# A change to a kernel

A Trainium2 kernel in raw Bass. Each change is traced through the code before it is run; then its result is given, and at the end why.

## The inputs

From the reference program:

~~~python
kernel_name = 'mk_seq_postln_d2_jaxref_r4_20e1a7'
~~~

The reference program's inputs, by name, type and shape:

~~~text
L0_attn_x: float32 [16, 512, 256]
L0_attn_conv_w: float32 [256, 4]
L0_attn_wq: float32 [256, 128]
L0_attn_wkg: float32 [256, 128]
L0_attn_wv: float32 [256, 256]
L0_attn_wg: float32 [256, 256]
L0_attn_bg: float32 [256]
L0_attn_wout: float32 [256, 256]
L0_attn_aug_balance: float32 [128]
L0_ffn_w_g: float32 [8, 256]
L0_ffn_c_fc: float32 [8, 256, 1024]
L0_ffn_c_proj: float32 [8, 1024, 256]
L1_attn_ln1_g: float32 [256]
L1_attn_ln1_b: float32 [256]
L1_attn_ln2_g: float32 [256]
L1_attn_ln2_b: float32 [256]
L1_attn_rms_in_w: float32 [256]
L1_attn_Wq: float32 [256, 256]
L1_attn_Wk: float32 [256, 256]
L1_attn_Wv: float32 [256, 512]
L1_attn_conv_q_w: float32 [256, 4]
L1_attn_conv_k_w: float32 [256, 4]
L1_attn_conv_v_w: float32 [512, 4]
L1_attn_Wa: float32 [256, 4]
L1_attn_dt_bias: float32 [4]
L1_attn_A_log: float32 [4]
L1_attn_Wb: float32 [256, 4]
L1_attn_Wg: float32 [256, 512]
L1_attn_o_norm_w: float32 [128]
L1_attn_Wo: float32 [512, 256]
L1_attn_W2: float32 [256, 256]
L1_attn_b2: float32 [256]
L1_ffn_fc1_A: float32 [64, 256, 64]
L1_ffn_fc1_B: float32 [64, 64, 1024]
L1_ffn_fc2_A: float32 [64, 1024, 64]
L1_ffn_fc2_B: float32 [64, 64, 256]
L1_ffn_fc1_logits: float32 [64]
L1_ffn_fc2_logits: float32 [64]
~~~

## The kernel

This version passes the check below. Parts that the changes do not touch are left out, as marked.

~~~python
from contextlib import ExitStack
import concourse.bass as bass
from concourse import mybir
F32 = mybir.dt.float32
I32 = mybir.dt.int32
U32 = mybir.dt.uint32
ALU = mybir.AluOpType
ACT = mybir.ActivationFunctionType
AX_X = mybir.AxisListType.X
P = 128
B, L, D = 16, 512, 256
NTOK = B * L
# ... lines 13 to 18 left out
MB = 256
NBLK = (NTOK * TOPK + EXPERTS * (MB - 1)) // MB
SLOTS = NBLK * MB
BLK = 512
# ... lines 23 to 51 left out
        ins = nc.vector.bn_stats(stats[:, t, :], z[:, t, :])
# ... lines 53 to 55 left out
        ins = nc.vector.bn_aggr(agg[:, t, :], stats[:, t, :])
# ... lines 57 to 60 left out
        ins = nc.vector.tensor_scalar(out[:, t, :], z[:, t, :], agg[:, t, 0:1], rstd[:, t:t + 1],
                                      ALU.subtract, ALU.mult)
# ... lines 63 to 71 left out
def route(nc, logits, slot_token, expert_of, get_at, weight, logits1, a1, b1, logits2, a2, b2, w1_out, w2_out):
# ... lines 73 to 76 left out
    with ExitStack() as ctx:
# ... lines 78 to 81 left out
        before = sb("before", [P, P])
# ... lines 83 to 126 left out
        with nc.Block() as block:
            @block.sync
            def _(sp):
# ... lines 130 to 134 left out
                def primitives(row, base, src_a, src_b, used, landed):
                    with sp.Fori(0, KT // DEEP) as t:
                        for u in range(DEEP):
                            for half in range(2):
                                k = sp.value_load(idx[row:row + 1, bass.ds(t * (2 * DEEP) + 2 * u + half, 1)], min_val=0, max_val=PRIM - 1)
                                rows = slice(half * RANK, (half + 1) * RANK)
                                if half == 0:
# ... lines 142 to 166 left out
            def _(act):
# ... lines 168 to 172 left out
                for n, landed, scaled, used in ((0, in1, scaled1, used1), (1, in2, scaled2, used2)):
# ... lines 174 to 178 left out
                    for m in range(4):
                        dst = w1s[:, m // 2, (m % 2) * 512:(m % 2) * 512 + 512] if n == 0 else \
                            w2s[:, 2 * m:2 * m + 2, :].rearrange("p a d -> p (a d)")
                        nc.scalar.copy(dst, acc[m][:]).then_inc(acc_out, 1)
            @block.tensor
            def _(pe):
                mm = nc.tensor.matmul
                def count(k):
                    pe.wait_ge(picked, k + 1)
                    pe.wait_ge(cst, 5)
                    flat = oh[k][:].rearrange("p t e -> p (t e)")
                    mm(p_before[k][:], before[:], flat, start=True, stop=True)
                    mm(p_total[k][:], ones[:, 0:P], flat, start=True, stop=True).then_inc(counted, 1)
# ... lines 192 to 213 left out
                for n, row in ((0, 0), (1, ROW2)):
                    for half in range(2):
                        ins = mm(acc[n][half * 64:half * 64 + 64, 0:KT], one[row:row + 1, :], ew[row:row + 1, half:SEL:2], start=True, stop=True)
# ... lines 217 to 223 left out
                for g in range(2 * NT // RING):
# ... lines 225 to 228 left out
                    elif g >= 7:
# ... lines 230 to 234 left out
            def _(dve):
# ... lines 236 to 270 left out
                flat = lambda x: x.rearrange("p e t -> p (e t)")
                dve.wait_ge(counted, 2)
                for k in range(2):
                    link(v.tensor_copy(total[k][:], p_total[k][:].rearrange("p (t e) -> p e t", e=EXPERTS)))
                    link(v.tensor_tensor_scan(flat(upto[:]), flat(nottile0[:]), flat(total[k][:]), 0.0, ALU.mult, ALU.add))
# ... lines 276 to 320 left out
def experts_mlp(nc, x_rows, slot_token, expert_of, w_in, w_out, out_rows):
    RT = MB // P
    J = FT // 2
    with ExitStack() as ctx:
        sb, ps, sem = opener(nc, ctx, "moe")
        two = lambda name, shape: [sb(f"{name}{i}", shape) for i in range(2)]
        ident = sb("ident", [P, P])
# ... lines 328 to 335 left out
        tp_ps = ps("tp", [P, DT, MB])
# ... lines 337 to 350 left out
        with nc.Block() as block:
# ... lines 352 to 368 left out
            def _(pool):
# ... lines 370 to 377 left out
                identity_tile(nc, pool, ident, id0, id1)
# ... lines 379 to 382 left out
                def step(n, u, h, one=True, second=True, third=True):
# ... lines 384 to 386 left out
                    dst = out_rows[bass.ds(n * MB, MB), :].rearrange("(t p) d -> p t d", p=P)
                    pool.wait_ge(o_ready, n + 1)
                    pool.dma_start(dst, osb[:]).then_inc(o_stored, 16)
# ... lines 390 to 394 left out
            def _(pe):
                def turn(n):
                    pe.wait_ge(x_in, n * (16 * RT) + 16 * RT)
                    for c in range(DT):
                        for t in range(RT):
                            ins = nc.tensor.transpose(tp_ps[:, c, t * P:(t + 1) * P], xin[t][:, c * P:(c + 1) * P], ident[:])
# ... lines 401 to 434 left out
            def _(act):
# ... lines 436 to 441 left out
                def turned(n):
                    act.wait_ge(x_turned, n + 1)
                    nc.scalar.copy(xT[:], tp_ps[:]).then_inc(xT_ready, 1)
# ... lines 445 to 469 left out
def mlp(nc, x_rows, w_in, w_out, out_rows, experts, blocks, gated_norm):
    RT = BLK // P
    with ExitStack() as ctx:
        sb, ps, sem = opener(nc, ctx, "ffn" if gated_norm else "moe")
        ident = sb("ident", [P, P])
# ... lines 475 to 482 left out
        tp_ps = [ps(f"tp{n}", [P, BLK]) for n in range(DT)]
# ... lines 484 to 502 left out
        with nc.Block() as block:
# ... lines 504 to 528 left out
            def _(pool):
                identity_tile(nc, pool, ident, id0, id1)
# ... lines 531 to 534 left out
                with pool.Fori(0, n_blocks) as n:
                    dst = out_rows[bass.ds(n * BLK, BLK), :].rearrange("(t p) d -> p t d", p=P)
# ... lines 537 to 544 left out
                    pool.dma_start(dst, osb[:]).then_inc(o_stored, 16)
# ... lines 546 to 548 left out
            def _(pe):
                def turn(n):
                    pe.wait_ge(x_in, n * 16 + 16)
                    pe.wait_ge(xT_ready, 2 * n + 1)
                    for c in range(DT):
                        for t in range(RT):
                            ins = nc.tensor.transpose(tp_ps[c][:, t * P:(t + 1) * P], xin[:, t, c * P:(c + 1) * P], ident[:])
# ... lines 556 to 586 left out
            def _(act):
                act.nop().then_inc(o_ready, 2)
                act.wait_ge(x_turned, 1)
                for c in range(DT):
                    nc.scalar.copy(xT[:, c, :], tp_ps[c][:]).then_inc(xT_ready, 1)
                with act.Fori(0, n_blocks) as n:
# ... lines 593 to 603 left out
                    for c in range(DT):
                        nc.scalar.copy(xT[:, c, :], tp_ps[c][:]).then_inc(xT_ready, 1)
# ... lines 606 to 632 left out
def linear_attention(nc, x_rows, xT_rows, conv_w, wq, wkg, wv, wg, bg, wout, aug_bal, w_gate, x1_rows, logits_out):
    with ExitStack() as ctx:
        sb, ps, sem = opener(nc, ctx, "gla")
        two = lambda name, shape: [sb(f"{name}{i}", shape) for i in range(2)]
        ident = sb("ident", [P, P])
# ... lines 638 to 688 left out
            def wait(name, n):
                assert 1 <= n <= per[name], name
                eng.wait_ge(s[name], b * per[name] + n)
            def done(name, n, ins):
                ins.then_inc(s[name], 1)
                wait(name, n)
            return wait, done
        flat = lambda x: x.rearrange("p a b -> p (a b)")
# ... lines 697 to 707 left out
        with nc.Block() as block:
            @block.sync
            def _(sp):
                for tile, src in ((cw, conv_w.rearrange("(t p) k -> p t k", p=P)), (wq_s, wq.rearrange("(t p) n -> p t n", p=P)),
                                  (wkg_s, wkg.rearrange("(t p) n -> p t n", p=P)), (wout_s, wout.rearrange("(t p) n -> p t n", p=P)),
                                  (wgate_s, w_gate.rearrange("(t p) n -> p t n", p=P))):
                    sp.dma_start(tile[:], src).then_inc(w_in, 16)
# ... lines 715 to 718 left out
                def load_x(b, u):
                    src = xT_rows[bass.ds(b * D, D), :].rearrange("(t p) l -> p t l", p=P)
                    sp.dma_start(xp[u][:, :, 3:3 + L], src).then_inc(x_in[u], 16)
                def load_res(b):
                    src = x_rows[bass.ds(b * L, L), :].rearrange("(t p) d -> p t d", p=P)
                    sp.dma_start(xres[:], src).then_inc(xres_in, 16)
# ... lines 725 to 742 left out
            def _(pool):
                cst = Chain(pool, pool_step)
                identity_tile(nc, pool, ident, id0, id1)
# ... lines 746 to 755 left out
                for half in range(2):
                    part = causal[rows(half), :].rearrange("p (h i) -> p h i", h=GH)
# ... lines 758 to 764 left out
                with pool.Fori(0, B) as b:
                    wait, _ = waiter(pool, b)
                    dst = x1_rows[bass.ds(b * L, L), :].rearrange("(t p) d -> p t d", p=P)
# ... lines 768 to 776 left out
                    pool.dma_start(dst, x1[:]).then_inc(x1_stored, 16)
# ... lines 778 to 785 left out
            def _(dve):
# ... lines 787 to 793 left out
                setup(v.memset(flat(Ab[:]), 0.0))
# ... lines 795 to 811 left out
                def gates(b):
# ... lines 813 to 816 left out
                    Chain(dve, gate_step, b)(v.tensor_tensor_scan(flat(G[:]), flat(notstart[:]), g[:], 0.0, ALU.mult, ALU.add))
# ... lines 818 to 828 left out
                def products(part, b, u):
                    wait, done = waiter(dve, b)
                    if part == 0:
                        wait("q", 1)
                        wait("E", 1)
                        done("qt", 1, tt(qt[:], flat(eR[:]), qs[:], ALU.mult))
                        wait("E", 2)
                        done("qhat", 1, tt(qhat[u][:], flat(eG[:]), qs[:], ALU.mult))
# ... lines 837 to 839 left out
                        done("aw", 1, tt(aw[:], qs[:], flat(k_[:]), ALU.mult))
# ... lines 841 to 852 left out
                def masked(t, b, u):
# ... lines 854 to 861 left out
                    elif t < TT - 1:
                        done("kvr", t + 1, tt(flat(kvm[:]), pKV[:], flat(blockmask[:]), ALU.mult))
# ... lines 864 to 874 left out
                def head_norm(part, b, u):
# ... lines 876 to 881 left out
                    elif part == 1:
# ... lines 883 to 886 left out
                    elif part == 2:
# ... lines 888 to 893 left out
                def tail(part, b):
                    wait, done = waiter(dve, b)
                    if part == 0:
                        dve.wait_ge(xres_in, b * 16 + 16)
                        for h in range(2):
                            wait("y", h + 1)
                            done("z", h + 1, tt(flat(z[:, 2 * h:2 * h + 2, :]), (pV, pW)[h][:], flat(xres[:, 2 * h:2 * h + 2, :]), ALU.add))
                        row_spread(nc, Chain(dve, tail_step, b * 2), z, stats, agg, var, TT, s["lnvar"], hold)
                    elif part == 1:
# ... lines 903 to 964 left out
            def _(act):
                a_op, copy = nc.scalar.activation, nc.scalar.copy
                def silu(b, u):
# ... lines 968 to 971 left out
                    done("xc", 1, a_op(flat(xc[:]), flat(yc[:]), ACT.Silu))
# ... lines 973 to 979 left out
                def squares(b, u):
                    wait, done = waiter(act, b)
                    wait("om", 1)
                    done("sq", 1, a_op(flat(sq[:]), flat(o[u][:]), ACT.Square))
                def exponents(part, b, u):
                    wait, done = waiter(act, b)
                    if part == 0:
                        wait("gg", 1)
                        done("ek", 1, a_op(ab[:], g[:], ACT.Exp))
                        done("k", 1, a_op(flat(k_[:]), ab[:], ACT.Copy, scale=-1.0, bias=1.0))
                        wait("D", 1)
                        done("E", 1, a_op(flat(eR[:]), flat(eR[:]), ACT.Exp))
                        done("E", 2, a_op(flat(eG[:]), flat(G[:]), ACT.Exp))
                        wait("D", 2)
                        done("E", 3, a_op(flat(khat[:]), flat(khat[:]), ACT.Exp))
# ... lines 995 to 1006 left out
                def values(t, b, u):
                    wait, done = waiter(act, b)
                    wait("vg", t + 1)
                    done("v", t + 1, copy(vg[u][:, t, :], (pV, pW)[t % 2][:]))
                def keys(b, u):
                    wait, done = waiter(act, b)
                    wait("kdp", 1)
                    for c in range(2):
                        done("kd", c + 1, copy(kd[u][rows(c), :, c, :], pA[rows(c), :].rearrange("p (t k) -> p t k", t=TT)))
                def turned(b, ps_name, name, dst):
                    wait, done = waiter(act, b)
                    wait(ps_name, 1)
                    for c in range(DT):
                        done(name, c + 1, copy(dst[:, c, :], (pA, pB)[c][:]))
# ... lines 1021 to 1024 left out
                def own(b, u):
                    wait, done = waiter(act, b)
                    wait("av", 1)
                    done("sig", 1, a_op(flat(sig[u][:]), flat(sig[u][:]), ACT.Tanh, scale=0.5))
# ... lines 1029 to 1063 left out
            def _(pe):
                mm, tp = nc.tensor.matmul, nc.tensor.transpose
# ... lines 1066 to 1082 left out
                def values(t, b):
# ... lines 1084 to 1086 left out
                    elif later(b, 1):
# ... lines 1088 to 1092 left out
                def scores(t, b, u):
# ... lines 1094 to 1099 left out
                    elif later(b, 0):
# ... lines 1101 to 1116 left out
                def outputs(t, b, u):
# ... lines 1118 to 1123 left out
                    elif later(b, 0):
# ... lines 1125 to 1134 left out
                def turn(src, name):
                    for c in range(DT):
                        for t in range(TT):
                            ins = tp((pA, pB)[c][:, t * P:(t + 1) * P], src[:, t, c * P:(c + 1) * P], ident[:])
                    mark(name, ins)
                def keys(b):
# ... lines 1141 to 1145 left out
                    for t in range(TT):
                        ins = tp(pA[:, t * P:(t + 1) * P], khat[:, 2 * t:2 * t + 2, :].rearrange("p c l -> p (c l)"), ident[:])
# ... lines 1148 to 1157 left out
                def tail(part, b, free):
# ... lines 1159 to 1169 left out
                    elif part == 1:
# ... lines 1171 to 1180 left out
                    elif part == 2:
# ... lines 1182 to 1231 left out
DH, KD, VD = 4, 64, 128
# ... lines 1233 to 1239 left out
def delta_rule(nc, x1_rows, slots_out, get_at, weight, ln1_g, ln1_b, rms_w, wq, wk, wv, conv_q, conv_k, conv_v, wa, dt_bias, a_log, wb, wg,
               o_norm, wo, ln2_g, ln2_b, w2, b2, x2_rows, hT_rows, blocks_out, blocks_in, x3_rows):
    with ExitStack() as ctx:
# ... lines 1243 to 1248 left out
        ident = sb("ident", [P, P])
# ... lines 1250 to 1266 left out
        got = [[sb(f"got{u}_{k}", [P, D]) for k in range(TOPK)] for u in range(TT)]
        ix = [sb(f"ix{u}", [P, TOPK], U32) for u in range(TT)]
        fz, xn, x2 = sb("fz", [P, TT, D]), sb("xn", [P, TT, D]), sb("x2", [P, TT, D])
        scr = sb("scr", [P, HV])
        sq = sb("sq", [P, TT, 2 * HK])
        ss = sb("ss", [P, TT])
        hT, hTg, h2T = sb("hT", [P, DT, L]), sb("hTg", [P, DT, L]), sb("h2T", [P, DT, L])
        y = sb("y", [P, 4, L])
        qk = sb("qk", [P, TT, 2, DH, KD])
        kb = sb("kb", [P, TT, DH, KD])
        kc = sb("kc", [P, 2, DH, KD])
        vn = sb("vn", [P, TT, DH, VD])
        v0, v1 = sb("v0", [P, 2, DH, VD]), two("v1_", [P, 2, DH, VD])
        gt = sb("gt", [P, TT, HV])
        XT0, XT1 = sb("XT0", [P, 6, 2 * P]), two("XT1_", [P, 6, 2 * P])
        t1, zr, z2, bt, sp_, a_, am = (sb(n, [P, TT, DH]) for n in ("t1", "zr", "z2", "bt", "sp", "a", "am"))
        ssq = sb("ssq", [P, 32])
        DT_, QD, U = ([sb(f"{n}{i}", [P, DH, P]) for i in range(k)] for n, k in (("DT", 2), ("QD", TT), ("U", TT)))
        Y = [sb(f"Y{i}", [P, DH, HP]) for i in range(2)]
        gam, gbn = two("gam", [P, 2, TT, DH]), two("gbn", [P, TT, DH])
        kd = sb("kd", [P, TT, DH, KD])
        R, QSe, dl = sb("R", [P, DH, VD]), sb("QSe", [P, DH, VD]), sb("dl", [P, DH, VD])
        S = sb("S", [P, H2, 2, VD])
        ov = sb("ov", [P, G])
        orr = sb("orr", [P, G])
        n1, xa, x3 = (sb(n, [P, TT, D]) for n in ("n1", "xa", "x3"))
        stats, agg, var, rstd = ([sb(f"{n}{i}", [P, TT] + w) for i in range(2)]
                                 for n, w in (("stats", [6]), ("agg", [2]), ("var", []), ("rstd", [])))
        o = sb("o", [P, TT, HV])
        bank = [ps(f"bank{n}", [P, 512]) for n in range(8)]
# ... lines 1297 to 1302 stand in the diff
                   gp=TT, gt=TT, aB=TT, DT=TT, kk=TT, na=TT, qd=TT, kd=TT, gs=1, gx=1, gb=1, rst=TT,
                   z=INV, T=MERGED, ut=INV, U=INV, y=INV, Ye=INV, Uf=TT, vmade=2, S=TT + 1, ks=TT, R=TT, qse=TT, dl=TT, de=TT, su=TT,
                   op=TT, o=TT, osq=TT, ov=1, orr=1, og=DH, oT=DH, oTe=DH, en=2, xe=2, tl_var=2, tl_rstd=2, n2=1, xa=1, n2T=2,
                   h2T=2, y2=2, yb=2, ge=1, x3=1)
        s = {n: sem("s_" + n) for n in per}
        w_in, aprep = sem("w_in"), sem("aprep")
        x1_in, got_in, got_used, ix_ready, gather = (sem(n) for n in "x1_in got_in got_used ix_ready gather".split())
        xn_stored, hT_stored, x2_in, hTg_in, x3_stored = (sem(n) for n in "xn_stored hT_stored x2_in hTg_in x3_stored".split())
        n_out, w_blk, v_out, t_in, base_step = (sem(n) for n in "n_out w_blk v_out t_in base_step".split())
        mix_step, ln_step, aff_step, cv_step, l2_step, soft_step, qk_step, gate_step, tail_step, last_step, res_step = (
            sem(n + "_step") for n in "mix ln aff cv l2 soft qk gate tail last res".split())
        id0, id1, cst, ready = sem("id0"), sem("id1"), sem("cst"), sem("ready")
        def waiter(eng, b):
            def wait(name, n):
                assert 1 <= n <= per[name], name
                eng.wait_ge(s[name], b * per[name] + n)
            def done(name, n, ins):
                ins.then_inc(s[name], 1)
                wait(name, n)
            return wait, done
        flat = lambda x: x.rearrange("p a b -> p (a b)")
        heads = lambda x: x.rearrange("p (h n) -> p h n", h=DH)
        later = lambda b, n: not isinstance(b, int) or b > n
        tokens = lambda t: slice(t * P, (t + 1) * P)
        half_tokens = lambda t: slice((t % 2) * P, (t % 2 + 1) * P)
        x_of = lambda t, u: XT0 if t < 2 else XT1[u]
        rows_of = lambda lv: slice(0, P) if lv < LEVELS - 1 else slice(HP, P)
        v_of = lambda t, u: (v0 if t < 2 else v1[u])[:, t % 2, :, :]
        def starts(period):
            period(-2, 0, ln=True)
            period(-1, 1, front=True, ln=True)
            period(0, 0, here=True, front=True, ln=True)
            period(1, 1, here=True, front=True, ln=True, past=True)
        def ends(period):
            period(B - 2, 0, here=True, front=True, past=True, end=True)
# ... lines 1338 to 1340 left out
        def loop(eng, period):
            starts(period)
            with eng.Fori(0, (B - 4) // 2) as i:
                for u in range(2):
                    period(i * 2 + 2 + u, u, here=True, front=True, ln=True, past=True, end=True)
            ends(period)
        with nc.Block() as block:
            @block.sync
            def _(sp):
# ... lines 1350 to 1354 left out
                for dst, src in ((wqkv[:, :, 0:HK], chan(wq)), (wqkv[:, :, HK:2 * HK], chan(wk)), (wqkv[:, :, 2 * HK:], chan(wv)),
# ... lines 1356 to 1359 left out
                    sp.dma_start(dst, src).then_inc(w_in, 16)
                with nc.allow_non_contiguous_dma(reason="a few hundred channel scales"):
                    for dst, src in ((rw[:], col(rms_w)), (g2[:], col(ln2_g)), (bb2[:], col(ln2_b)), (onw[:], col(o_norm))):
                        sp.dma_start(dst, src).then_inc(w_in, 16)
# ... lines 1364 to 1383 left out
                def period(b, u, here=False, front=False, ln=False, past=False, end=False):
                    if ln and later(b, -2):
                        src = by_row(x1_rows, b + 2)
                        sp.wait_ge(s["hT_ps"], b + 2)
                        sp.dma_start(fz[:], src).then_inc(x1_in, 16)
                    if here:
                        send_blocks(0, b)
                    if here:
                        return_blocks(0, b)
                        src = by_part(hT_rows, b)
# ... lines 1394 to 1396 left out
                        sp.dma_start(hTg[:], src).then_inc(hTg_in, 16)
                    if ln:
                        dst = by_row(x2_rows, b + 2)
                        sp.wait_ge(s["xn"], b + 3)
                        sp.dma_start(dst, xn[:]).then_inc(xn_stored, 16)
                    if here:
                        send_blocks(1, b)
                    if end:
                        dst = by_row(x3_rows, b - 2)
                        sp.wait_ge(s["x3"], b - 1)
                        sp.dma_start(dst, x3[:]).then_inc(x3_stored, 16)
                    if here:
                        return_blocks(1, b)
                        src = by_row(x2_rows, b)
# ... lines 1411 to 1413 left out
                        sp.dma_start(x2[:], src).then_inc(x2_in, 16)
                    if ln:
                        dst = by_part(hT_rows, b + 2)
                        sp.wait_ge(s["hT"], b * 2 + 6)
                        sp.dma_start(dst, hT[:]).then_inc(hT_stored, 16)
# ... lines 1419 to 1421 left out
            def _(pool):
# ... lines 1423 to 1435 left out
                identity_tile(nc, pool, ident, id0, id1)
                pool.wait_ge(id1, 1)
                def constants():
# ... lines 1439 to 1444 left out
                    for lv in range(BASE, LEVELS - 1):
                        half, blocks = 1 << lv, P // (2 << lv)
                        m = level[:, lv - BASE, :].rearrange("p (m n) -> p m n", n=half)
                        link(nc.gpsimd.affine_select(out=m, in_=m, compare_op=ALU.is_ge, fill=0.0, base=-half,
                                                     pattern=[[-2 * half, blocks], [0, half]], channel_multiplier=1))
                        link(nc.gpsimd.affine_select(out=m, in_=m, compare_op=ALU.is_gt, fill=0.0, base=2 * half,
                                                     pattern=[[2 * half, blocks], [0, half]], channel_multiplier=-1))
# ... lines 1452 to 1458 left out
                    nc.gpsimd.tensor_copy(id4[:], ident[:].unsqueeze(1).broadcast_to([P, DH, P])).then_inc(ready, 1)
                def power(b, src, out, gate, gate_n, name, width):
                    wait, _ = waiter(pool, b)
                    wait(gate, gate_n)
                    nc.gpsimd.tensor_tensor(out, src, mhalf[:, 0:width], ALU.pow).then_inc(s[name], 1)
# ... lines 1464 to 1477 left out
                def period(b, u, here=False, front=False, ln=False, past=False, end=False):
# ... lines 1479 to 1490 left out
                    if front:
# ... lines 1492 to 1504 left out
            def _(dve):
                v = nc.vector
                tt, stt, ts = v.tensor_tensor, v.scalar_tensor_tensor, v.tensor_scalar
                def weights_ready():
# ... lines 1509 to 1512 left out
                    wo_link(ts(flat(wo_s[:]), flat(wo_s[:]), onw[:, 0:1], None, ALU.mult))
# ... lines 1514 to 1558 left out
                def conv(n, b):
# ... lines 1560 to 1562 left out
                    for d in range(1, 4):
                        ins = stt(y[:, n % 4, d:L], bank[FRONT[n % 2]][:, 0:L - d], cw[:, n, 3 - d:4 - d], y[:, n % 4, d:L], ALU.mult, ALU.add)
# ... lines 1565 to 1580 left out
                def rates(part, b):
                    wait, done = waiter(dve, b)
                    link = Chain(dve, soft_step, b * 13)
                    if part == 0:
                        wait("ab_ps", 1)
                        ab = bank[FRONT[0]][:, 0:TT * 2 * DH].rearrange("p (t n) -> p t n", t=TT)
# ... lines 1587 to 1613 left out
                def values_beta(half, b, u):
                    wait, done = waiter(dve, b)
                    wait("te", NP_)
                    two = slice(2 * half, 2 * half + 2)
                    done("vb", half + 1, tt((v0, v1[u])[half][:], vn[:, two, :, :], bt[:, two, :].unsqueeze(3).broadcast_to([P, 2, DH, VD]), ALU.mult))
                def scan(pair, b):
                    wait, done = waiter(dve, b)
                    for t in (2 * pair, 2 * pair + 1):
# ... lines 1622 to 1625 left out
                        elif later(b, 0):
                            dve.wait_ge(s["kd"], (b - 1) * TT + t + 3)
                        done("DT", t + 1, v.tensor_tensor_scan(flat(DT_[i][:]), bank[CHUNK[i]][:], flat(id4[:]), 0.0, ALU.mult, ALU.add))
# ... lines 1629 to 1641 left out
                def merge(lv, t, b):
                    wait, done = waiter(dve, b)
                    i, half = t % 2, 1 << lv
# ... lines 1645 to 1650 left out
                    first = T[:, i, :, :].rearrange("p h (m k n) -> p h m k n", k=2, n=half)[:, :, :, 0, :]
                    mask = level[:, lv - BASE, :].rearrange("p (m n) -> p m n", n=half).unsqueeze(1)
                    done("T", turn_of(t, lv - BASE, LEVELS - 1 - BASE), v.copy_predicated(first, mask.broadcast_to([P, DH, HP // half, half]),
                                                               z.rearrange("p h (m n) -> p h m n", n=half)))
# ... lines 1655 to 1657 left out
                def chunk(t, part, b, u):
# ... lines 1659 to 1664 left out
                    elif part == 2:
# ... lines 1666 to 1672 left out
                def gated(half, b):
                    wait, done = waiter(dve, b)
                    link = Chain(dve, gate_step, b * 2)
                    link.n = half
                    wait("osq", 2 * half + 2)
                    wait("gt", 2 * half + 2)
                    two = slice(2 * half, 2 * half + 2)
# ... lines 1680 to 1684 left out
                def residual(p, b):
# ... lines 1686 to 1689 left out
                    done("xe", p + 1, tt(flat(xa[:, 2 * p:2 * p + 2, :]), bank[MIX[p]][:], flat(x2[:, 2 * p:2 * p + 2, :]), ALU.add))
# ... lines 1691 to 1697 left out
                def bias(p, b):
# ... lines 1699 to 1702 left out
                    done("yb", p + 1, tt(x3[:, 2 * p:2 * p + 2, :], bank[SIDE][:].rearrange("p (t d) -> p t d", t=2),
# ... lines 1704 to 1714 left out
                def period(b, u, here=False, front=False, ln=False, past=False, end=False):
# ... lines 1716 to 1718 left out
                    for slot in range(2 * (LEVELS + 1)):
# ... lines 1720 to 1727 left out
                        if front and 1 <= slot <= NP_:
# ... lines 1729 to 1731 left out
                        if slot == 15:
                            if front:
# ... lines 1734 to 1758 left out
                        if slot == 7 and front:
                            lengths(b + 1)
                        if slot == 9 and front:
                            rates(0, b + 1)
                            unit(b + 1)
                        if slot == 10 and front:
# ... lines 1765 to 1774 left out
                        if slot == 13 and front:
# ... lines 1776 to 1779 left out
                        if slot == 14 and front:
# ... lines 1781 to 1787 left out
            def _(act):
                a_op, copy = nc.scalar.activation, nc.scalar.copy
# ... lines 1790 to 1798 left out
                def turned(b):
# ... lines 1800 to 1803 left out
                    for c in range(DT):
                        done("hT", c + 1, a_op(hT[:, c, :], bank[FRONT[c]][:], ACT.Copy, scale=rw[:, c:c + 1]))
                def tap(n, b):
                    wait, done = waiter(act, b)
                    wait("pj", n + 1)
                    done("tap", n + 1, a_op(y[:, n % 4, :], bank[FRONT[n % 2]][:], ACT.Copy, scale=cw[:, n, 3:4]))
                def conv_silu(n, b):
                    wait, done = waiter(act, b)
                    wait("cv", n + 1)
                    done("si", n + 1, a_op(y[:, n % 4, :], y[:, n % 4, :], ACT.Silu))
                def spread_out(n, b):
                    wait, done = waiter(act, b)
                    wait("tk", n + 1)
                    src = bank[FRONT[n % 2]][:].rearrange("p (t c) -> p t c", t=TT)
                    if n < 4:
                        dst = qk[:, :, n // 2, 2 * (n % 2):2 * (n % 2) + 2, :].rearrange("p t h d -> p t (h d)")
                    else:
                        dst = vn[:, :, n - 4, :]
                    done("te", n + 1, copy(dst, src))
                def rates(part, b, u):
                    wait, done = waiter(act, b)
                    if part == 0:
                        wait("ab", 1)
                        done("beta", 1, a_op(bt[:], bt[:], ACT.Sigmoid))
                        done("abs", 1, a_op(sp_[:], t1[:], ACT.Abs))
                        done("abs", 2, a_op(sp_[:], sp_[:], ACT.Exp, scale=-1.0))
                    else:
                        wait("g_in", 1)
                        done("a", 1, a_op(a_[:], sp_[:], ACT.Exp))
                        wait("gs", 1)
                        done("gx", 1, a_op(gam[u][:].rearrange("p a t h -> p (a t h)"), bank[FRONT[1]][:, 0:2 * G], ACT.Exp))
                def channels(half, b, u):
                    wait, done = waiter(act, b)
                    dst = (XT0, XT1[u])[half]
# ... lines 1838 to 1844 stand in the diff
                    wait("DT", t + 1)
                    for h in range(DH):
                        ins = a_op(kd[:, t, h, :], k_of[:, h, :], ACT.Copy, scale=DT_[t % 2][:, h, P - 1:P])
                    done("kd", t + 1, ins)
                def squares_qk(b):
                    _, done = waiter(act, b)
                    done("qsq", 1, a_op(sq[:].rearrange("p t n -> p (t n)"), qk[:].rearrange("p t a h d -> p (t a h d)"), ACT.Square))
                def unit_o(h, b):
                    wait, done = waiter(act, b)
                    act.wait_ge(gate_step, b * 2 + 2)
                    wait("orr", 1)
                    for t in range(TT):
                        part = o[:, t, h * VD:(h + 1) * VD]
                        ins = a_op(part, part, ACT.Copy, scale=orr[:, t * DH + h:t * DH + h + 1])
                    done("og", h + 1, ins)
                def keep_keys(b):
                    _, done = waiter(act, b)
                    done("kc", 1, copy(kc[:], qk[:, 2:4, 1, :, :]))
                def gate(t, b):
                    wait, done = waiter(act, b)
                    wait("gp", t + 1)
                    done("gt", t + 1, a_op(gt[:, t, :], bank[SIDE][:], ACT.Silu))
                def squares(t, b):
                    wait, done = waiter(act, b)
                    wait("o", t + 1)
                    for h in range(DH):
                        ins = a_op(scr[:, h * VD:(h + 1) * VD], o[:, t, h * VD:(h + 1) * VD], ACT.Square,
                                   accum_out=ov[:, t * DH + h:t * DH + h + 1])
                    done("osq", t + 1, ins)
                def chunk(t, part, b, u):
# ... lines 1875 to 1880 left out
                    elif part == 1:
                        wait("dl", t + 1)
                        done("de", t + 1, copy(dl[:], heads(bank[CHUNK[0]][:])))
# ... lines 1884 to 1887 left out
                def half_level(lv, t, b):
# ... lines 1889 to 1891 left out
                    done("U", n, copy(U[t][:], heads(bank[UT][:])))
                    wait("y", n)
                    done("Ye", n, copy(Y[i][rows_of(lv), :, :], bank[YZ[i]][rows_of(lv), 0:DH * HP].rearrange("p (h c) -> p h c", h=DH)))
                def turned_o(c, b):
                    wait, done = waiter(act, b)
                    wait("oT", c + 1)
                    done("oTe", c + 1, copy(y[:, c, :], bank[TURN_O[c]][:]))
                def turned_n(c, b):
                    wait, done = waiter(act, b)
                    wait("n2T", c + 1)
                    done("h2T", c + 1, a_op(h2T[:, c, :], bank[SIDE][:], ACT.Identity, scale=g2[:, c:c + 1], bias=bb2[:, c:c + 1]))
                def gelu(b):
                    wait, done = waiter(act, b)
                    wait("yb", 2)
                    done("ge", 1, a_op(flat(x3[:]), flat(x3[:]), ACT.Gelu))
                def period(b, u, here=False, front=False, ln=False, past=False, end=False):
# ... lines 1908 to 1910 left out
                    for slot in range(2 * (LEVELS + 1)):
# ... lines 1912 to 1928 left out
                        if front and 2 <= slot <= NP_ + 1:
# ... lines 1930 to 1937 left out
                        if front and 1 <= slot <= NP_:
# ... lines 1939 to 1943 left out
                        if front and slot == 6:
# ... lines 1945 to 1947 left out
                        if front and slot < NP_:
# ... lines 1949 to 1955 left out
                        if front and slot == 9:
# ... lines 1957 to 1962 left out
                        if front and slot == 11:
                            rates(1, b + 1, w)
                        if front and slot == 12:
                            channels(0, b + 1, w)
                        if front and slot == 13:
                            channels(1, b + 1, w)
# ... lines 1969 to 1977 left out
            def _(pe):
                pe.wait_ge(w_in, 16 * 20)
                pe.wait_ge(id1, 1)
                mm, tp = nc.tensor.matmul, nc.tensor.transpose
                def mark(name, ins):
                    ins.then_inc(s[name], 1)
                def turn_h(b):
                    wait, _ = waiter(pe, b)
                    wait("h", 1)
                    for c in range(DT):
                        for t in range(TT):
                            ins = tp(bank[FRONT[c]][:, tokens(t)], fz[:, t, c * P:(c + 1) * P], ident[:])
                    mark("hT_ps", ins)
                def project(n, b):
                    wait, _ = waiter(pe, b)
                    wait("hT", 2) if n < 2 else wait("te", n - 1)
                    for c in range(DT):
                        ins = mm(bank[FRONT[n % 2]][:], wqkv[:, c, n * P:(n + 1) * P], hT[:, c, :], start=(c == 0), stop=(c == DT - 1))
                    mark("pj", ins)
                def to_tokens(n, b):
                    wait, _ = waiter(pe, b)
                    wait("si", n + 1)
                    for t in range(TT):
                        ins = tp(bank[FRONT[n % 2]][:, tokens(t)], y[:, n % 4, tokens(t)], ident[:])
                    mark("tk", ins)
                def rates(b):
                    wait, _ = waiter(pe, b)
                    wait("te", NP_ - 1)
                    for t in range(TT):
                        for c in range(DT):
# ... lines 2008 to 2014 stand in the diff
                        wait("qn", 1)
# ... lines 2016 to 2030 stand in the diff
                    if t == 0:
                        pe.wait_ge(hTg_in, b * 16 + 16)
                    else:
                        wait("gt", t)
                    for c in range(DT):
                        ins = mm(bank[SIDE][:], hTg[:, c, tokens(t)], wg_s[:, c, :], start=(c == 0), stop=(c == DT - 1))
                    mark("gp", ins)
                def chunk(t, part, b, u):
                    wait, _ = waiter(pe, b)
                    X, at = x_of(t, u), half_tokens(t)
                    if part == 0:
                        wait("S", t + 1)
                        for n in range(H2):
                            mm(bank[CHUNK[0]][:, 2 * n * VD:2 * (n + 1) * VD], X[:, 2 + n, at], flat(S[:, n, :, :]), start=True, stop=True)
                        if t > 0:
                            wait("o", t)
                        for n in range(H2):
                            ins = mm(bank[CHUNK[1]][:, 2 * n * VD:2 * (n + 1) * VD], X[:, n, at], flat(S[:, n, :, :]), start=True, stop=True)
                        mark("ks", ins)
                    elif part == 1:
                        wait("Uf", t + 1)
                        wait("R", t + 1)
                        for h in range(DH):
                            ins = mm(bank[CHUNK[0]][:, h * VD:(h + 1) * VD], U[t][:, h, :], R[:, h, :], start=True, stop=True)
                        mark("dl", ins)
                    else:
                        wait("kd", t + 1)
                        wait("de", t + 1)
                        for h in range(DH):
                            r = slice((h % 2) * KD, (h % 2 + 1) * KD)
# ... lines 2061 to 2066 left out
                def spread_rates(pair, b):
                    wait, _ = waiter(pe, b)
                    wait("am", 1)
                    for t in (2 * pair, 2 * pair + 1):
                        for h in range(DH):
                            ins = mm(bank[CHUNK[t % 2]][:, h * P:(h + 1) * P], am[:, t, h:h + 1].broadcast_to([P, P]), ident[:],
                                     start=True, stop=True)
                        mark("aB", ins)
                def reach(b):
# ... lines 2076 to 2079 left out
                    mm(bank[FRONT[1]][:, 0:G], upto[:], rates_in, start=True, stop=True)
                    mark("gs", mm(bank[FRONT[1]][:, G:2 * G], ones[:], rates_in, start=True, stop=True))
                def key_products(pair, b, u):
                    wait, _ = waiter(pe, b)
                    wait("qkT", 3 * pair + 3)
                    for t in (2 * pair, 2 * pair + 1):
                        X, at = x_of(t, u), half_tokens(t)
                        if pair:
                            wait("Uf", t - 1)
                        for h in range(DH):
                            r, n, dst = slice((h % 2) * KD, (h % 2 + 1) * KD), h // 2, bank[KKB[t % 2][h % 2]]
                            mm(dst[:, n * P:(n + 1) * P], X[r, 2 + n, at], X[r, 4 + n, at], start=True, stop=True)
                            ins = mm(dst[:, (2 + n) * P:(3 + n) * P], X[r, 2 + n, at], X[r, n, at], start=True, stop=True)
                        mark("kk", ins)
                def first_half(lv, t, b):
                    wait, _ = waiter(pe, b)
                    i, half = t % 2, 1 << lv
# ... lines 2097 to 2103 left out
                    for h in range(DH):
                        ins = tp(bank[UT][:, h * P:(h + 1) * P], T[:, i, h, :], ident[:])
                    mark("ut", ins)
                    for h in range(DH):
                        first = T[:, i, h, :].rearrange("p (m k n) -> p m k n", k=2, n=half)[:, :, 0, :]
                        ins = mm(bank[YZ[i]][rows_of(lv), h * HP:(h + 1) * HP].rearrange("p (m n) -> p m n", n=half),
# ... lines 2110 to 2123 left out
                def turn_o(c, b):
                    wait, _ = waiter(pe, b)
                    wait("og", c + 1)
                    for t in range(TT):
                        ins = tp(bank[TURN_O[c]][:, tokens(t)], o[:, t, c * P:(c + 1) * P], ident[:])
                    mark("oT", ins)
                def mix_out(p, b):
                    wait, _ = waiter(pe, b)
                    wait("oTe", DH)
                    for t in (2 * p, 2 * p + 1):
                        for c in range(DH):
                            ins = mm(bank[MIX[p]][:, (t % 2) * D:(t % 2 + 1) * D], y[:, c, tokens(t)], wo_s[:, c, :],
                                     start=(c == 0), stop=(c == DH - 1))
                    mark("en", ins)
                def turn_n(c, b):
                    wait, _ = waiter(pe, b)
                    wait("h2T", c) if c else wait("n2", 1)
                    for t in range(TT):
                        ins = tp(bank[SIDE][:, tokens(t)], n1[:, t, c * P:(c + 1) * P], ident[:])
                    mark("n2T", ins)
                def dense(p, b):
                    wait, _ = waiter(pe, b)
                    wait("yb", 1) if p else wait("h2T", 2)
                    for t in (2 * p, 2 * p + 1):
                        for c in range(DT):
                            ins = mm(bank[SIDE][:, (t % 2) * D:(t % 2 + 1) * D], h2T[:, c, tokens(t)], w2_s[:, c, :],
                                     start=(c == 0), stop=(c == DT - 1))
                    mark("y2", ins)
                def period(b, u, here=False, front=False, ln=False, past=False, end=False):
                    w = 1 - u
                    if isinstance(b, int) and b == -1:
                        pe.wait_ge(ready, 1)
# ... lines 2156 to 2163 stand in the diff
                            first_half(lv, 2 * pair, b)
                        t, part = CHUNK_AT.get(slot, (None, None))
                        if t is not None and t >= 2 and past:
                            if slot == 0 and here:
                                pe.wait_ge(s["DT"], b * TT + 2)
                            chunk(t, part, b - 1, w)
                        if t is not None and t < 2 and here:
                            if slot == 9:
                                pe.wait_ge(s["DT"], b * TT + TT)
                            chunk(t, part, b, u)
                        if here and lv < 0:
                            if slot == 0 and past:
                                pe.wait_ge(s["Uf"], b * TT)
                            if slot == 0 and end:
                                pe.wait_ge(s["yb"], (b - 1) * 2)
                            key_products(pair, b, u)
                        if slot == 7 and here:
                            if past:
                                pe.wait_ge(s["o"], b * TT)
                            spread_rates(1, b)
                        if slot == 15 and front:
                            if here:
# ... lines 2186 to 2196 stand in the diff
                            if here:
                                pe.wait_ge(s["qd"], b * TT + TT)
                            for c in range(DH - 1):
                                turn_o(c, b - 1)
                        if front and 2 <= slot <= NP_ + 1:
                            to_tokens(slot - 2, b + 1)
                        if here and lv >= BASE:
                            second_half(lv, 2 * pair, b)
                            second_half(lv, 2 * pair + 1, b)
                        if past and 1 <= slot <= TT:
                            if slot == 1 and here:
                                pe.wait_ge(s["qd"], b * TT + 2)
                            elif slot == 1 and end:
                                pe.wait_ge(s["yb"], (b - 1) * 2)
                            gate(slot - 1, b - 1)
                        if front and slot < NP_:
                            project(slot, b + 1)
                        if past and slot == 9:
                            turn_o(DH - 1, b - 1)
                        if front and slot == 11:
                            reach(b + 1)
# ... lines 2218 to 2224 stand in the diff
                            if front:
                                pe.wait_ge(s["qkT"], (b + 2) * 6)
                            turn_h(b + 2)
                        if past and slot == 15:
                            dense(1, b - 1)
                loop(pe, period)
INPUTS = dict(
    L0_attn_x=(B, L, D), L0_attn_conv_w=(D, 4), L0_attn_wq=(D, DK_ALL), L0_attn_wkg=(D, DK_ALL), L0_attn_wv=(D, D),
    L0_attn_wg=(D, D), L0_attn_bg=(D,), L0_attn_wout=(D, D), L0_attn_aug_balance=(DK_ALL,),
    L0_ffn_w_g=(EXPERTS, D), L0_ffn_c_fc=(EXPERTS, D, FF), L0_ffn_c_proj=(EXPERTS, FF, D),
    L1_attn_ln1_g=(D,), L1_attn_ln1_b=(D,), L1_attn_ln2_g=(D,), L1_attn_ln2_b=(D,), L1_attn_rms_in_w=(D,),
    L1_attn_Wq=(D, DH * KD), L1_attn_Wk=(D, DH * KD), L1_attn_Wv=(D, DH * VD), L1_attn_conv_q_w=(DH * KD, 4),
    L1_attn_conv_k_w=(DH * KD, 4), L1_attn_conv_v_w=(DH * VD, 4), L1_attn_Wa=(D, DH), L1_attn_dt_bias=(DH,),
    L1_attn_A_log=(DH,), L1_attn_Wb=(D, DH), L1_attn_Wg=(D, DH * VD), L1_attn_o_norm_w=(VD,), L1_attn_Wo=(DH * VD, D),
    L1_attn_W2=(D, D), L1_attn_b2=(D,),
    L1_ffn_fc1_A=(PRIM, D, RANK), L1_ffn_fc1_B=(PRIM, RANK, FF), L1_ffn_fc2_A=(PRIM, FF, RANK),
    L1_ffn_fc2_B=(PRIM, RANK, D), L1_ffn_fc1_logits=(PRIM,), L1_ffn_fc2_logits=(PRIM,))
def build_program(nc, a, out_rows):
    scratch = lambda name, rows, cols: nc.dram_tensor(name, (rows, cols), F32).ap()
    x1_rows, x3_wide = scratch("token_rows", NTOK, D), scratch("mixed_rows", NTOK + BLK, D)
    x3_rows = x3_wide[0:NTOK, :]
    logits = scratch("router_logits", NTOK, EXPERTS)
    x2_rows, hT_rows = scratch("normed_rows", NTOK, D), scratch("channel_rows", B * P, DT * L)
    blocks = (2 * DH, P // SUB_, SUB_, SUB_)
    blocks_out, blocks_in = (nc.dram_tensor(name, blocks, F32).ap() for name in ("blocks_out", "blocks_in"))
    slots_out = scratch("slots_out", SLOTS, D)
    w1, w2 = scratch("ffn_w1", D, FF), scratch("ffn_w2", FF, D)
    linear_attention(nc, a["x_rows"], a["xT_rows"], *[a["L0_attn_" + n] for n in
                     ("conv_w", "wq", "wkg", "wv", "wg", "bg", "wout", "aug_balance")], a["w_gate"], x1_rows, logits)
    with ExitStack() as ctx:
# ... lines 2255 to 2264 left out
def kernel(**inputs):
# ... lines 2266 to 2282 left out
    out_rows = nc.dram_tensor("out_rows", (NTOK, D), F32, kind="ExternalOutput").ap()
# ... lines 2284 to 2286 left out
~~~

## The check

Each version is built for the chip and then run in the instruction-level simulator with its race detector on. The run must end, and the outputs must be finite and agree with the reference within bounds. A version can fail by a data race, a semaphore race, a deadlock, NaN or inf, wrong values, a read of memory that it has not written, or a refusal by the build. The simulator fills memory that was never written with NaN and refuses most reads of bytes that still belong to an earlier tile.

## Change 1, to the kernel above

~~~diff
--- before.py
+++ after.py
@@ -1297,6 +1297,7 @@
         UT, YZ, SIDE, CHUNK, FRONT = 0, (1, 2), 3, (4, 5), (6, 7)
         TURN_O, MIX = (UT, YZ[0], YZ[1], SIDE), (SIDE, UT)
         KKB = ((UT, YZ[0]), (YZ[1], SIDE))
+        TURN_K = (*FRONT, SIDE)
         INV, MERGED = TT * (LEVELS - BASE), TT * (LEVELS - 1 - BASE)
         per = dict(ln_var=2, ln_rstd=2, xn=1, u=1, qsq=1, ss=1, ssv=1, ssr=1, h=1, hT_ps=1, hT=2, pj=NP_, tap=NP_, cv=NP_, si=NP_, tk=NP_,
                    te=NP_, ab_ps=1, ab=1, beta=1, abs=2, g_in=1, a=1, am=1, l2v=1, l2r=1, qn=1, kb=1, kc=1, vb=2, bk=6, qkT=6,
@@ -1838,7 +1839,7 @@
                     for m in range(3):
                         n = 3 * half + m
                         wait("bk", n + 1)
-                        done("qkT", n + 1, copy(dst[:, 2 * m:2 * m + 2, :], bank[FRONT[n % 2]][:].rearrange("p (a c) -> p a c", a=2)))
+                        done("qkT", n + 1, copy(dst[:, 2 * m:2 * m + 2, :], bank[TURN_K[m]][:].rearrange("p (a c) -> p a c", a=2)))
                 def decay_keys(t, b):
                     wait, done = waiter(act, b)
                     k_of = qk[:, t, 1, :, :] if t < 2 else kc[:, t - 2, :, :]
@@ -2008,7 +2009,7 @@
                             ins = mm(bank[FRONT[0]][:, t * 2 * DH:(t + 1) * 2 * DH], hT[:, c, tokens(t)], wab[:, c, :],
                                      start=(c == 0), stop=(c == DT - 1))
                     mark("ab_ps", ins)
-                def channels(half, b):
+                def channels(half, b, past):
                     wait, _ = waiter(pe, b)
                     if half == 0:
                         wait("te", NP_)
@@ -2016,15 +2017,18 @@
                         wait("kb", 1)
                     for m in range(3):
                         use = 3 * half + m
-                        if use >= 2:
-                            wait("qkT", use - 1)
+                        if use >= 3:
+                            wait("qkT", use - 2)
+                        elif use == 2:
+                            if past:
+                                pe.wait_ge(s["xe"], b * 2 - 1)
                         elif use == 1:
                             wait("gx", 1)
                         for n in (2 * m, 2 * m + 1):
                             for t in (2 * half, 2 * half + 1):
                                 src = (kb[:, t, :, :] if n >= 4 else qk[:, t, n // 2, :, :])[:, 2 * (n % 2):2 * (n % 2) + 2, :]
                                 at = (n % 2) * 2 * P + (t % 2) * P
-                                ins = tp(bank[FRONT[use % 2]][:, at:at + P], flat(src), ident[:])
+                                ins = tp(bank[TURN_K[m]][:, at:at + P], flat(src), ident[:])
                         mark("bk", ins)
                 def gate(t, b):
                     wait, _ = waiter(pe, b)
@@ -2156,8 +2160,6 @@
                         pe.wait_ge(aprep, 3)
                     for slot in range(2 * (LEVELS + 1)):
                         pair, lv = slot // (LEVELS + 1), slot % (LEVELS + 1) - 1
-                        if past and slot == 10:
-                            mix_out(0, b - 1)
                         if here and lv >= BASE:
                             if slot == 13 and past:
                                 pe.wait_ge(s["xe"], b * 2)
@@ -2186,11 +2188,15 @@
                                 pe.wait_ge(s["o"], b * TT + 2)
                             spread_rates(0, b + 1)
                         if past and slot == 14:
+                            if front:
+                                pe.wait_ge(s["qkT"], (b + 2) * 6)
                             turn_n(0, b - 1)
                         if past and slot == 15:
                             dense(0, b - 1)
                         if here and lv >= BASE:
                             first_half(lv, 2 * pair + 1, b)
+                        if past and slot == 10:
+                            mix_out(0, b - 1)
                         if front and slot == 9:
                             rates(b + 1)
                         if past and slot == 9:
@@ -2218,7 +2224,7 @@
                         if past and slot == 11:
                             mix_out(1, b - 1)
                         if front and slot in (12, 13):
-                            channels(slot - 12, b + 1)
+                            channels(slot - 12, b + 1, past)
                         if past and slot == 14:
                             turn_n(1, b - 1)
                         if ln and slot == 15:
~~~

### Trace

1. The diff, hunk by hunk.
 - `TURN_K = (*FRONT, SIDE)`, which is banks (6, 7, 3).
 - ACT `channels`: the source bank goes from `FRONT[n % 2]` to `TURN_K[m]`.
 - PE `channels`: new parameter `past`; from use 3 on it waits `qkT` at `use - 2`; use 2 waits `xe` at `b * 2 - 1` when `past`; the transposes write `TURN_K[m]`.
 - PE `period`: `mix_out(0, b - 1)` at slot 10 moves below `first_half`.
 - Slot 14: new wait on `qkT` at `(b + 2) * 6` before `turn_n(0, b - 1)` when `front`.
 - The call becomes `channels(slot - 12, b + 1, past)`.

2. Do producer and consumer name the same bank? PE writes `bank[TURN_K[m]]` for use = 3*half + m. ACT reads `bank[TURN_K[m]]` for n = 3*half + m. Uses 0..5 go to banks 6, 7, 3, 6, 7, 3 on both sides. ACT waits `bk` at n + 1 before the copy. The mapping agrees. Each transpose is fp32 into PSUM, [128,128] at offsets up to 3*128, so one bank holds it. The operands are legal.

3. Reuse inside one batch. Use 3 writes bank 6 and waits `qkT` 1, which is the copy of use 0. Use 4 writes bank 7 and waits `qkT` 2, the copy of use 1. Use 5 writes bank 3 and waits `qkT` 3, the copy of use 2. Every bank is read before it is rewritten. Use 1 keeps `wait("gx", 1)`, which covers the gate sums that `reach` leaves in bank 7. Use 0 waits `te` at `NP_`. With `wait("qn", 1)` those lines close it.

4. Bank 3 is new for this job, so its other tenants matter. `SIDE` serves `key_products` at slots 0 and 8 (`KKB[1][1]`), `gate` at slots 1 to 4, `turn_o(3)` at slot 9, `mix_out(0)` at slot 10 (`MIX[0]`), `turn_n` at slot 14 and `dense` at slot 15. Just before slot 12 in a period with `past`, the content is the result of `mix_out(0, b - 1)`, which DVE reads in `residual(0, b - 1)` and reports as `xe`. A wait on that event is therefore needed, and the Trainium skill's PSUM page says that two engines on one bank and quadrant at once raise a collision error. The question is whether the number is right.

5. The number. `per` has `xe=2`. `residual(p, b)` does `done("xe", p + 1, ...)`, whose wait is `b * per[name] + n`. For batch c the two residuals bring `xe` to 2c+1 and 2c+2. In period b the batch under residual is b - 1, the one `mix_out(0, b - 1)` and `mix_out(1, b - 1)` feed: values 2b-1 and 2b. The old line `pe.wait_ge(s["xe"], b * 2)` at slot 13, inside `period`, fits: it asks for both residuals of batch b - 1.

6. The new line stands inside `channels`, where the parameter `b` is not the period's. The call is `channels(slot - 12, b + 1, past)`. With period number q, the inner b is q + 1, and the wait asks for `xe` >= 2*(q + 1) - 1 = 2q + 1. The event that frees bank 3 is 2q - 1. The wait is two too high: it names the first residual of batch q, not of batch q - 1.

7. Run by hand. `period(-2)` has no front. `period(-1)` and `period(0)` have `front` and not `past`, so use 2 passes with no `xe` wait. `period(1, 1, here, front, ln, past)`: at slot 10 PE issues `mix_out(0, 0)`, at slot 11 `mix_out(1, 0)`. At slot 12 it calls `channels(0, 2, True)`. Use 0 and use 1 are issued. Use 2 waits `xe` >= 2*2 - 1 = 3. The increments available are those of `residual(0, 0)` and `residual(1, 0)`, which make `xe` 2.

8. Who makes the third? `residual(0, 1)`, reading `bank[MIX[0]]` after `mix_out(0, 1)` marks `en`. The call `mix_out(0, b - 1)` with b - 1 = 1 is in `period(2)` slot 10, later on the same PE instruction stream. PE stands at the wait in period 1 slot 12 and cannot reach it. The residual's own wait lines (1686 to 1689) are left out. Even if they waited on nothing, DVE would need to get into period 2, slot 10 or beyond. Between lie DVE steps that need PE work: the `merge` calls of pair 1 in slots 13 to 15 of period 1 need `first_half` products, which PE issues after slot 12. DVE stops too.

9. Could `xe` have an extra starting increment, such as the `act.nop().then_inc(o_ready, 2)` of `mlp`? The printed `done` waits for `b * per + n` as the completion of its own instruction, and the slot 13 wait takes 2b as the end of both residuals of batch b - 1. With a start offset both would be empty. Nothing printed adds one.

10. A middle trip, q = 6: the wait would be 13, with 12 the most that batches 0 to 5 can give. The same gap appears on every trip, so the first `past` period with `front` is where it stops.

11. The remaining places. Slot 10: does `first_half` now come before `mix_out(0)` and overwrite `UT` while `turn_o(0)` is unread? Slot 10 has lv = 1. The guard `lv >= BASE` carries the slot 13 wait, where lv = 4, which suggests that `BASE` is 4; its definition is left out. At that value slot 10 has no `first_half`, and the move alters nothing there.

12. Slot 14: `qkT` at (b + 2)*6 is all six copies of batch b + 1, since batch c ends at 6c + 6. `channels(1, b + 1)` has been issued at slot 13, so ACT can reach it. The value is right, and it frees bank 3 before `turn_n(0)`.

13. In periods without `past`, use 2 has no wait of its own. In `period(-1)` bank 3 has no earlier tenant. In `period(0)` `key_products(1, 0)` leaves bank 3 at slot 8. Its DVE readers are in left-out lines, so whether `qn`, `gx` or a like wait stands after them stays open. At the next period's slot 0, `key_products` waits only `qkT` 3 of its batch, but `turn_h` at slot 15 has waited `(b + 2) * 6` on the same queue, so use 5 has been copied.

14. Weighing. The wait on `xe` names the wrong batch because the argument is b + 1. PE then waits for a residual whose matmul it has yet to issue, on every schedule. The unguarded bank 3 of `period(0)` is at most a possibility and rests on unseen lines. The forecast is a deadlock at slot 12 of period 1.

Verdict before the run: it deadlocks (chance of passing: 3 in 100).

### Result

The version deadlocked.

~~~text
DeadlockException: Deadlock detected!
simulate(): machine quiescent with 17 timeline(s) still parked — deadlock:
  Core 0: DVE waits for PE, PE waits for DVE.
  The program has branches, so an instruction said to be still to come may never run.
  Core 0: DVE is stuck at I-9420 (Memset, kernel.py:1651): gdr_s_z (Sem144) is 18 and must be >= 19. PE I-14615 (Matmult, kernel.py:2124) would add 1, but comes 31 instructions after I-14578, where PE is stuck; 53 more instructions would add to it.
  Core 0: PE is stuck at I-14578 (Matmult, kernel.py:2031): gdr_s_xe (Sem168) 
~~~

## Trying a fix

Steps 6 to 8 found this. PE I-14578 at line 2031 is parked on `gdr_s_xe`, where the message is cut; `gdr_s_z` 18 against 19 leaves DVE at batch 1, pair 1. Inside `channels`, `b` is the period's plus one, so the count must be `b * 2 - 3`.

~~~diff
--- before.py
+++ after.py
@@ -2022,5 +2022,5 @@
                         elif use == 2:
                             if past:
-                                pe.wait_ge(s["xe"], b * 2 - 1)
+                                pe.wait_ge(s["xe"], b * 2 - 3)
                         elif use == 1:
                             wait("gx", 1)
~~~

In period 1 the wait becomes `xe` >= 1, which `residual(0, 0)` supplies after `mix_out(0, 0)`, already issued at slot 10. It still protects bank 3. The new risk is that DVE reaches that residual only after work behind the parked transpose. In period 0, use 2 relies on `qn` and `gx` following the DVE reads of `key_products(1, 0)`, which is likely but rests on left-out lines. The other new count, `qkT`, holds. Chance of passing: 85 in 100.

The patched version passed the check.

The run confirms that `b * 2 - 3` lets PE pass and that no second fault shows in the simulator; the patched version was not run on a chip. The patch cures the fault, gives up no part of the change, and the code shows no other place to mend. Placing DVE at batch 1, pair 1 assumed `BASE` 4 and `LEVELS` 7, both left out. That `qn` and `gx` order bank 3 in `period(0)` remains likely, not proven.

## Why change 1 failed

The deciding rule, from the code, is that a wait may not need an increment that depends on later work of its own queue. Before the change `channels` stayed in the `FRONT` banks, so use 2 waited only on `qkT` and needed no `xe`. A chip would hang too (not run); the Trainium skill's page on debugging hangs lists unsatisfiable semaphore waits as a cause.

The trace in hindsight. The forecast before change 1 was right. Steps 6 and 7 decided it, and both hold.

Step 8's DVE half is borne out: DVE waits for a PE matmul behind the one where PE is stuck. Step 9's doubt about a starting increment on `xe` is closed: one extra would still leave 3 within reach in period 1, and PE would not have parked there. Step 11 guessed `BASE` at 4 from the slot 13 guard, its definition being left out; the DVE count fits that if `LEVELS` is 7. Its remark that the move alters nothing at slot 10 looked only at `first_half`: the move also puts `mix_out(0, b - 1)` behind any `chunk` call of slot 10, and `CHUNK_AT`, which would show whether there is one, is left out. That order had no part in the deadlock, and the patched version keeps it and passes.

Step 13 left open bank 3 in `period(0)`, where use 2 has no wait of its own. The patched version keeps those lines and passes the check; the DVE lines that would protect the bank are not printed, and the pass settles nothing about the chip.

To carry over. When a wait moves or is added inside a helper called with a shifted batch index, substitute the call's argument and check, for every period that takes the branch, that the count names the event meant and that the increment asked for does not depend on work queued later on the waiting engine.
